# A change to a kernel

A Trainium2 kernel in raw Bass. Each change is traced through the code before it is run; then its result is given, and at the end why.

## The inputs

From the reference program:

~~~python
kernel_name = 'mk_xattn_seq_d1_seqx_r2_ba63a2'
_drawn_inputs = setup_inputs
def setup_inputs(seed: int=0):
    np.random.seed(seed)
    _w = jnp.asarray
    def _rec_inputs():
        import jax
        import jax.numpy as jnp
        _rk = jax.random.key(seed)
        x = -0.0003929 + 0.9999 * jax.random.normal(jax.random.fold_in(_rk, 1), (16, 512, 512), jnp.float32)
        _lenS = 512 - jax.random.randint(jax.random.fold_in(_rk, 7), (16,), 0, max(1, 512 // 4) + 1, jnp.int32)
        _lenS2 = 77 - jax.random.randint(jax.random.fold_in(_rk, 8), (16,), 0, max(1, 77 // 4) + 1, jnp.int32)
        _ctx_1024P = jax.random.normal(jax.random.fold_in(_rk, 11), (16, 16, 512), jnp.float32)
        _ctx_1024c = jax.random.dirichlet(jax.random.fold_in(_rk, 511), 0.3 * jnp.ones((16,), jnp.float32), (16, 77))
        _ctx_1024t = jnp.einsum('bsk,bkd->bsd', _ctx_1024c, _ctx_1024P)
        _ctx_1024t = _ctx_1024t * jax.lax.rsqrt(jnp.mean(jnp.square(_ctx_1024t)) + 1e-12) * 0.953939
        ctx_1024 = 2.81802e-05 + 1.00001 * (_ctx_1024t + 0.3 * jax.random.normal(jax.random.fold_in(_rk, 611), (16, 77, 512), jnp.float32))
        _validS = jnp.arange(512)[None, :] < _lenS[:, None]
        _validS2 = jnp.arange(77)[None, :] < _lenS2[:, None]
        _causal = jnp.tril(jnp.ones((512, 512), dtype=bool))
        mask_BxS_ff1 = jnp.where(jnp.ones((16, 512), dtype=bool), 1.0, 0.0).astype(jnp.float32)
        return (x, ctx_1024, mask_BxS_ff1)
    x, ctx_1024, mask_BxS_ff1 = _rec_inputs()
    def _L0_xattn_setup():
        import jax, jax.numpy as jnp
        import numpy as np
        B, L, D = (8, 1024, 512)
        key = jax.random.key(seed)
        ks = jax.random.split(key, 12)
        s = 1.0 / np.sqrt(D)
        return {'q': jax.random.normal(ks[0], (B, L, D), jnp.float32), 'k': jax.random.normal(ks[1], (B, L, D), jnp.float32), 'v': jax.random.normal(ks[2], (B, L, D), jnp.float32), 'mask': jnp.ones((B, L), jnp.float32), 'Wq': jax.random.normal(ks[3], (D, D), jnp.float32) * s, 'bq': jnp.zeros((D,), jnp.float32), 'Wk': jax.random.normal(ks[4], (D, D), jnp.float32) * s, 'bk': jnp.zeros((D,), jnp.float32), 'Wv': jax.random.normal(ks[5], (D, D), jnp.float32) * s, 'bv': jnp.zeros((D,), jnp.float32), 'Wg': jax.random.normal(ks[6], (2 * D, D), jnp.float32) * (1.0 / np.sqrt(2 * D)), 'bg': jnp.zeros((D,), jnp.float32)}
    _L0_xattn_all = _L0_xattn_setup()
    _L0_xattn_in = {k: v for k, v in _L0_xattn_all.items() if k in ('Wq', 'bq', 'Wk', 'bk', 'Wv', 'bv', 'Wg', 'bg')}
    del _L0_xattn_all
    return {'x': x, 'ctx_1024': ctx_1024, 'mask_BxS_ff1': mask_BxS_ff1, 'L0_xattn_Wq': _L0_xattn_in['Wq'], 'L0_xattn_bq': _L0_xattn_in['bq'], 'L0_xattn_Wk': _L0_xattn_in['Wk'], 'L0_xattn_bk': _L0_xattn_in['bk'], 'L0_xattn_Wv': _L0_xattn_in['Wv'], 'L0_xattn_bv': _L0_xattn_in['bv'], 'L0_xattn_Wg': _L0_xattn_in['Wg'], 'L0_xattn_bg': _L0_xattn_in['bg']}
def setup_inputs(seed=0):
    import zlib
    import numpy as np
    out = dict(_drawn_inputs(seed))
    spreads = {'L0_xattn_bq': (0.0, 0.551),
     'L0_xattn_bk': (0.0, 0.8),
     'L0_xattn_bv': (0.0, 0.1),
     'L0_xattn_bg': (0.0, 0.654)}
    factors = {}
    for name, (base, spread) in spreads.items():
        noise = np.random.default_rng([zlib.crc32(name.encode()), seed]).standard_normal(out[name].shape)
        drawn = base * np.exp(spread * noise) if base else spread * noise
        out[name] = jnp.asarray(drawn.astype(out[name].dtype))
    for name, factor in factors.items():
        out[name] = (out[name] * factor).astype(out[name].dtype)
    return out
~~~

## The kernel

This version passes the check below. Parts that the changes do not touch are left out, as marked.

~~~python
from contextlib import ExitStack
import concourse.bass as bass
import concourse.mybir as mybir
from concourse.alu_op_type import AluOpType as ALU
F32 = mybir.dt.float32
F32R = mybir.dt.float32r
ACT = mybir.ActivationFunctionType
AX = mybir.AxisListType
P = 128
B, L, D = 16, 512, 512
S = 77
SP = S + 1
C = D // P
T = L // P
HI, LO = 0, 1
SCALE = float(D) ** -0.5
NT = B * T
# ... lines 18 to 23 stand in the diff
TOP = 3 * Q
DUP = S - (TOP - S)
K_B = TOP + DUP - Q
SB_ORDER = [12, 13, 14, 15] + list(range(12))
PRODUCTS = [(HI, HI), (HI, LO), (LO, HI)]
JOBS = [("g", c) for c in range(C)] + [("wqg", c) for c in range(C)]
JOBS += [("mt", m * C + c) for m in range(MB) for c in range(C)]
JOBS.insert(-1, ("v", 0))
for _k in range(1, KT + 1):
    JOBS += [("vT", _k - 1)]
    JOBS += [("v", _k)] if _k < KT else []
    JOBS += [("vg", _k - 1)]
# ... lines 36 to 42 stand in the diff
    return max(m for m in range(NJ) if bank_of(m) == i) + 1
BASE = 16640
# ... lines 45 to 51 stand in the diff
G0 = V0 + 4096
H0 = G0 + 3 * 2048
def build(nc, io):
    with ExitStack() as es:
        es.enter_context(nc.sbuf_tensor("slab", [P, 53120], F32))
        def sb(name, at, shape, dt=F32):
# ... lines 58 to 66 stand in the diff
        wg1 = sb("wg1", A0 + 8192, [P, 2, C, D], F32R)
        mt = sb("mt", A0, [P, 2, C, KEYS], F32R)
# ... lines 69 to 83 stand in the diff
        wg1T_raw = sb("wg1T_raw", F0, [P, C, D])
        wg2_raw = sb("wg2_raw", F0 + 2048, [P, C, D])
        v_st = [sb(f"v_st{i}", V0 + i * 2048, [P, 2, 2 * D], F32R) for i in range(2)]
        out_sb = sb("out_sb", V0, [P, T, D])
        tanh_sb = sb("tanh_sb", V0 + 2048, [P, 2, D])
        prod_sb = sb("prod_sb", V0 + 3072, [P, 2, D])
        wqT_raw, wkT_raw, wg1_raw = (sb(n, G0 + i * 2048, [P, C, D]) for i, n in enumerate(("wqT_raw", "wkT_raw", "wg1_raw")))
        wq_rows, wv_raw, wk_rows = (sb(n, G0 + i * 2048, [P, C, D]) for i, n in enumerate(("wq_rows", "wv_raw", "wk_rows")))
        ctx_rows = [sb(f"ctx_rows{i}", G0 + i * 2048, [S, 4, D]) for i in range(3)] + [sb("ctx_rows3", F0, [S, 4, D])]
        x_raw = sb("x_raw", G0, [P, C, L])
        x_rows = [sb(f"x_rows{i}", G0 + (i + 1) * 2048, [P, T, D]) for i in range(2)]
        v_f = sb("v_f", H0, [P, D])
        bq_row = sb("bq_row", H0, [P, D])
        vg_f = sb("vg_f", H0 + 512, [P, D])
        bk_row = sb("bk_row", H0 + 512, [P, D])
        btot_pc = sb("btot_pc", H0 + 512, [P, D])
        bv_row = sb("bv_row", H0 + 1024, [P, D])
        btot_row = sb("btot_row", H0 + 1536, [P, D])
        u_row = sb("u_row", H0 + 2048, [P, D])
        dot_tmp = sb("dot_tmp", H0 + 2560, [P, D])
# ... lines 104 to 110 stand in the diff
        gb_c = sb("gb_c", H0 + 3376, [P, C])
        bg_c = sb("bg_c", H0 + 3384, [P, C])
# ... lines 113 to 118 stand in the diff
        wg1_in, ctxT_in = ([sem(f"{w}_in{c}") for c in range(C)] for w in ("wg1", "ctxT"))
        wq_rows_in, wk_rows_in, wg1T_in, wv_in, wg2_in = (sem(n) for n in ("wq_rows_in", "wk_rows_in", "wg1T_in", "wv_in", "wg2_in"))
        ctx_in = [sem(f"ctx_in{i}") for i in range(4)]
        brow_in, bv_in, bg_in, mask_in = sem("brow_in"), sem("bv_in"), sem("bg_in"), sem("mask_in")
        u_out, u_in, gb_out, gb_in = sem("u_out"), sem("u_in"), sem("gb_out"), sem("gb_in")
        v_stored, vg_stored = ([sem(f"{v}_stored{i}") for i in range(2)] for v in ("v", "vg"))
        vext_in = [sem(f"vext_in{i}") for i in range(2)]
        xT_in = [sem(f"xT_in{c}") for c in range(C)]
        x_in = [[sem(f"x_in{i}{h}") for h in range(T // 2)] for i in range(2)]
        stored = [sem(f"stored{t}") for t in range(T)]
        zeros_made = sem("zeros_made")
        ident_zeroed, ident_made, half_made = sem("ident_zeroed"), sem("ident_made"), sem("half_made")
        qk_hi, qk_lo, wg1_hi, wg1_lo = sem("qk_hi"), sem("qk_lo"), sem("wg1_hi"), sem("wg1_lo")
        ctxT_hi, ctxT_lo = sem("ctxT_hi"), sem("ctxT_lo")
        wv_hi, wv_lo, wg2_hi, wg2_lo = sem("wv_hi"), sem("wv_lo"), sem("wg2_hi"), [sem(f"wg2_lo{i}") for i in range(2)]
        job_done, job_hi, job_drained = sem("job_done"), sem("job_hi"), sem("job_drained")
# ... lines 135 to 146 stand in the diff
            + [("gb", c) for c in range(C)] + [("sb", b) for b in SB_ORDER])}
        HALVED = {s: n + 1 for n, s in enumerate(s for s in JOBS if s[0] in ("g", "wqg", "mt", "vT"))}
        x_v = io["x"].rearrange("b (t p) d -> b t p d", p=P)
        out_v = io["out"].rearrange("b (t p) d -> b t p d", p=P)
        def f32(ap):
            return ap.bitcast(F32)
        def row(ap):
            return ap.rearrange("(a n) -> a n", a=1).broadcast_to([P, D])
        def mcols(m):
            return slice((m // C) * MCOLS, (m // C + 1) * MCOLS)
        block = es.enter_context(nc.Block())
        @block.sync
        def _(sync):
# ... lines 160 to 168 left out
            sync.wait_ge(qk_lo, 2 * C)
# ... lines 170 to 201 left out
            def load_xT(b, chunks=range(C)):
                for c in chunks:
                    sync.dma_start(x_raw[:, c], io["xT"][b, :, c]).then_inc(xT_in[c], 16)
# ... lines 205 to 212 left out
            def load_vext(b):
                i, r = b % 2, b * SP
                sync.dma_start(f32(v_ext[i][0:S, 0, :]), v_dram[r:r + S, HI, :]).then_inc(vext_in[i], 16)
                sync.dma_start(f32(v_ext[i][0:S, 1, :]), v_dram[r:r + S, HI, :]).then_inc(vext_in[i], 16)
                sync.dma_start(f32(v_ext[i][S:TOP, 0, :]), v_dram[r + DUP:r + S, LO, :]).then_inc(vext_in[i], 16)
                sync.dma_start(f32(v_ext[i][TOP:P, 0, :]), v_dram[r:r + Q, LO, :]).then_inc(vext_in[i], 16)
                sync.dma_start(f32(v_ext[i][S:K_B, 1, :]), v_dram[r + DUP - (K_B - S):r + DUP, LO, :]).then_inc(vext_in[i], 16)
# ... lines 220 to 223 left out
            for k in range(KT):
                if k == KT - 1:
                    sync.wait_ge(job_done, J["v", KT - 1] + 1)
# ... lines 227 to 235 left out
                    load_xT(0, (2, 3))
                if k == 6:
                    sync.wait_ge(dots_made, DOT["sb", 7] + 1)
# ... lines 239 to 245 stand in the diff
                load_rows(1, h)
            wait_stored(KT)
            for b in range(B):
                if 1 <= b < B - 1:
                    sync.wait_ge(attn_done, b * T)
                    load_vext(b + 1)
                if b + 2 < B:
                    sync.wait_ge(xT_lo, (b + 2) * C)
                    load_xT(b + 2)
                for t in range(T):
                    sync.wait_ge(out_made, b * T + t + 1)
                    sync.dma_start(out_v[b, t], out_sb[:, t, :]).then_inc(stored[t], 16)
                    if t % 2 and b + 2 < B:
                        load_rows(b + 2, t // 2)
            for t in range(T):
                sync.wait_ge(stored[t], 16 * B)
        @block.tensor
        def _(pe):
            def products(ps, lhs, rhs, chunks=range(C)):
                for c in chunks:
                    for n, (s, m) in enumerate(PRODUCTS):
                        last = pe.matmul(ps, lhs(s, c), rhs(m, c), start=(c == 0 and n == 0), stop=(c == C - 1 and n == 2))
                return last
            def bank_free(n):
                if before_in_bank(n):
                    pe.wait_ge(job_drained, before_in_bank(n))
# ... lines 272 to 277 left out
            for c in range(C):
                for n, (s, m) in enumerate(PRODUCTS):
                    if n == 0:
                        pe.wait_ge(qk_hi, 2 * c + 2)
                    else:
                        pe.wait_ge(qk_lo, 2 * c + n)
                    for cc in range(C):
                        last = pe.matmul(bank[bank_of(J["g", cc])][:, :], wkT[:, s, c, cc * P:(cc + 1) * P], wqT[:, m, c, :],
                                         start=(c == 0 and n == 0), stop=(c == C - 1 and n == 2))
                        if c == C - 1 and n == 2:
                            last.then_inc(job_done, 1)
            for k in range(C):
                ps = ps_of(("wqg", k))
                for c in range(C):
                    if k == 0:
                        pe.wait_ge(wg1_lo, c + 1)
                    last = products(ps[:, :], lambda s, c: wqT[:, s, c, k * P:(k + 1) * P], lambda s, c: wg1[:, s, c, :], (c,))
                last.then_inc(job_done, 1)
            def value(k):
                n = KROWS[k]
                ps = ps_of(("v", k))
                if k == 0:
                    pe.wait_ge(wv_lo, C)
                products(ps[0:n, :], lambda s, c: ctxT[:, s, c, k * P:k * P + n], lambda s, c: wv[:, s, c, :]).then_inc(job_done, 1)
            for m in range(MB * C):
                k = m % C
                if m == MB * C - 1:
                    value(0)
                ps = ps_of(("mt", m))
                if m == 0:
                    pe.wait_ge(job_drained, J["g", C - 1] + 1)
                for c in range(C):
                    if m == 0:
                        pe.wait_ge(ctxT_lo, c + 1)
                    last = products(ps[:, 0:MCOLS], lambda s, c: g_s[:, s, c, k * P:(k + 1) * P],
                                    lambda s, c: ctxT[:, s, c, mcols(m)], (c,))
                last.then_inc(job_done, 1)
            def turn_v(k):
                n = KROWS[k]
                ps = ps_of(("vT", k))
                pe.wait_ge(job_drained, J["v", k] + 1)
# ... lines 319 to 412 stand in the diff
                act.activation(dst, src, ACT.Copy).then_inc(made, 1)
            def job_hi_of(step, dst, src):
                act.wait_ge(job_done, J[step] + 1)
                act.activation(dst, src, ACT.Copy).then_inc(job_hi, 1)
            def xT_hi_of(b):
# ... lines 418 to 426 stand in the diff
                act.wait_ge(qk_in[c], 32)
                hi(wqT[:, HI, c], wqT_raw[:, c], qk_hi)
                hi(wkT[:, HI, c], wkT_raw[:, c], qk_hi)
            for c in range(C):
                act.wait_ge(wg1_in[c], 16)
                hi(wg1[:, HI, c], wg1_raw[:, c], wg1_hi)
            for c in range(C):
                job_hi_of(("g", c), g_s[:, HI, c], bank[bank_of(J["g", c])][:, :])
            for c in range(C):
# ... lines 436 to 442 stand in the diff
                act.wait_ge(job_drained, J["v", k] + 1)
                if k >= 2:
                    act.wait_ge(v_stored[k % 2], 16 * (k // 2))
                hi(v_st[k % 2][0:n, HI, 0:D], v_f[0:n, :], v_hi)
            for m in range(MB * C):
                k = m % C
                if m == MB * C - 1:
                    v_hi_of(0)
                act.wait_ge(job_done, J["mt", m] + 1)
                act.activation(mt[:, HI, k, mcols(m)], bank[bank_of(J["mt", m])][:, 0:MCOLS], ACT.Identity,
                               bias=wqbk_c[:, k:k + 1]).then_inc(job_hi, 1)
                if m == 2:
                    act.wait_ge(wv_in, 16)
                    for c in range(C):
                        hi(wv[:, HI, c], wv_raw[:, c], wv_hi)
            def vT_hi_of(k):
                n = KROWS[k]
                ps = bank[bank_of(J["vT", k])][:, :].rearrange("p (c k) -> p c k", c=C)
                job_hi_of(("vT", k), vT[k % 2][:, HI, :, 0:n], ps[:, :, 0:n])
            vT_hi_of(0)
            act.wait_ge(wg2_in, 16)
            act.wait_ge(job_done, J["mt", MB * C - 1] + 1)
            for c in range(C):
                hi(wg2[:, HI, c], wg2_raw[:, c], wg2_hi)
            for k in range(KT + 1):
                if k >= 2:
                    vT_hi_of(k - 1)
                if k == KT - 1:
                    act.wait_ge(xT_lo, C)
                    for c in range(C):
                        act.dma_start(x_raw[:, c], io["xT"][1, :, c]).then_inc(xT_in[c], 16)
                if 1 <= k < KT:
                    v_hi_of(k)
                if k == 7:
                    act.wait_ge(dots_made, DOT["sb", 15] + 1)
# ... lines 478 to 524 stand in the diff
                dve.wait_ge(sem_, value)
                dve.tensor_tensor(dst, src, f32(hi_), ALU.subtract).then_inc(made, 1)
            def job_lo_of(step, dst, src, hi_):
                dve.wait_ge(job_hi, HALVED[step])
                dve.tensor_tensor(dst, src, f32(hi_), ALU.subtract).then_inc(job_drained, 1)
            def dot(name, rows, row_, col):
                if DOT[name]:
                    dve.wait_ge(dots_made, DOT[name])
                dve.tensor_tensor_reduce(dot_tmp[0:rows.shape[0], :], rows, row_, 1.0, 0.0, ALU.mult, ALU.add, col).then_inc(dots_made, 1)
            def ctx_dot(b):
                if b == SB_ORDER[0]:
# ... lines 536 to 550 stand in the diff
                    dve.wait_ge(v_hi, k)
                    dve.wait_ge(v_lo, k)
                dve.wait_ge(job_done, J["v", k] + 1)
                dve.tensor_tensor(v_f[0:n, :], bank[bank_of(J["v", k])][0:n, :], bv_row[0:n, :], ALU.add).then_inc(job_drained, 1)
            dve.memset(zeros[:, :], 0.0).then_inc(zeros_made, 1)
            for c in range(C):
                lo(wqT[:, LO, c], wqT_raw[:, c], wqT[:, HI, c], qk_hi, 2 * c + 1, qk_lo)
                lo(wkT[:, LO, c], wkT_raw[:, c], wkT[:, HI, c], qk_hi, 2 * c + 2, qk_lo)
            for c in range(C):
                lo(wg1[:, LO, c], wg1_raw[:, c], wg1[:, HI, c], wg1_hi, c + 1, wg1_lo)
            for c in range(C):
                job_lo_of(("g", c), g_s[:, LO, c], bank[bank_of(J["g", c])][:, :], g_s[:, HI, c])
# ... lines 563 to 569 stand in the diff
            for c in range(C):
                dot(("wqbk", c), wq_rows[:, c], bk_row[:, :], wqbk_c[:, c:c + 1])
            dve.wait_ge(dots_made, DOT["wqbk", C - 1] + 1)
            for m in range(MB * C):
                k = m % C
                if m == MB * C - 1:
                    dve.wait_ge(bv_in, 16)
                    add_bv(0)
                dve.wait_ge(job_hi, HALVED["mt", m])
                dve.scalar_tensor_tensor(mt[:, LO, k, mcols(m)], bank[bank_of(J["mt", m])][:, 0:MCOLS], wqbk_c[:, k:k + 1],
                                         f32(mt[:, HI, k, mcols(m)]), ALU.add, ALU.subtract).then_inc(job_drained, 1)
# ... lines 581 to 591 left out
                if m == 10:
                    dve.wait_ge(dots_made, DOT["gb", C - 1] + 1)
                    dve.tensor_tensor(btot_c[:, :], gb_c[:, :], bg_c[:, :], ALU.add).then_inc(btot_made, 1)
                    dve.wait_ge(mask_in, 16)
                    dve.tensor_scalar(half_mask[:, :], mask_c[:, :], 0.5, None, ALU.mult).then_inc(half_made, 1)
            for k in range(KT + 1):
                if k >= 1:
                    n = KROWS[k - 1]
                    ps = bank[bank_of(J["vT", k - 1])][:, :].rearrange("p (c k) -> p c k", c=C)
                    job_lo_of(("vT", k - 1), vT[(k - 1) % 2][:, LO, :, 0:n], ps[:, :, 0:n], vT[(k - 1) % 2][:, HI, :, 0:n])
                if k == 1:
                    for c in range(0, C, 2):
                        lo(wg2[:, LO, c], wg2_raw[:, c], wg2[:, HI, c], wg2_hi, c + 1, wg2_lo[0])
                if 1 <= k <= B // 2:
                    ctx_dot(SB_ORDER[2 * k - 2])
                if 1 <= k < KT:
# ... lines 608 to 618 stand in the diff
                        dve.wait_ge(gb_in, 16)
                        dve.tensor_copy(btot_row[:, :].rearrange("p (c k) -> p c k", c=C),
                                        btot_pc[:, :].rearrange("p (k c) -> p c k", c=C)).then_inc(btot_turned, 1)
# ... lines 622 to 624 left out
                        dve.wait_ge(vg_lo, k - 1)
                    dve.wait_ge(job_done, J["vg", k - 1] + 1)
# ... lines 627 to 658 stand in the diff
                    dve.wait_ge(stored[t], b * 16)
                elif t == 0:
# ... lines 661 to 685 stand in the diff
                pool.tensor_tensor(dst, src, f32(hi_), ALU.subtract).then_inc(made, 1)
            def xT_lo_of(b, chunks=range(C)):
# ... lines 688 to 697 stand in the diff
            def v_lo_of(k):
                n = KROWS[k]
                pool.wait_ge(v_hi, k + 1)
                lo(v_st[k % 2][0:n, LO, 0:D], v_f[0:n, :], v_st[k % 2][0:n, HI, 0:D], v_lo)
            v_lo_of(0)
            for c in range(1, C, 2):
                pool.wait_ge(wg2_hi, c + 1)
                lo(wg2[:, LO, c], wg2_raw[:, c], wg2[:, HI, c], wg2_lo[1])
# ... lines 706 to 719 stand in the diff
    from concourse.bass_utils import run_bass_kernel_spmd
    def chunks(w):
# ... lines 722 to 725 left out
    ctx_p = np.concatenate([ctx, np.zeros((B, 1, D), ctx.dtype)], axis=1).reshape(KEYS, D)
    laid = {
        "x": np.ascontiguousarray(x),
        "xT": np.ascontiguousarray(x.transpose(0, 2, 1).reshape(B, C, P, L).transpose(0, 2, 1, 3)),
        "ctx": np.ascontiguousarray(ctx.reshape(B, S, C, P).transpose(0, 1, 3, 2).reshape(B, S, D)),
        "ctxT": chunks(ctx_p.T),
        "mask": np.ascontiguousarray(np.asarray(inputs["mask_BxS_ff1"]).reshape(B * T, P).T),
        "wqT": chunks(wq.T), "wq": chunks(wq), "wkT": chunks(wk.T), "wk": chunks(wk), "wv": chunks(wv),
        "wg1": chunks(wg[0:D]), "wg2": chunks(wg[D:2 * D]), "wg1T": chunks(wg[0:D].T),
        "bq": np.ascontiguousarray(bq), "bk": np.ascontiguousarray(bk), "bv": np.ascontiguousarray(bv),
        "bg": np.ascontiguousarray(bg.reshape(C, P).T),
# ... lines 737 to 739 left out
    for name, a in laid.items():
        arrays[f"in_{name}"] = a
        io[name] = nc.dram_tensor(f"in_{name}", a.shape, mybir.dt.from_np(a.dtype), kind="ExternalInput").ap()
# ... lines 743 to 746 left out
~~~

## The check

Each version is built for the chip and then run in the instruction-level simulator with its race detector on. The run must end, and the outputs must be finite and agree with the reference within bounds. A version can fail by a data race, a semaphore race, a deadlock, NaN or inf, wrong values, a read of memory that it has not written, or a refusal by the build. The simulator fills memory that was never written with NaN and refuses most reads of bytes that still belong to an earlier tile. The race detector takes semaphore waits and drains, with what follows from them, as order. Queue order serves between TensorE's matmuls and transposes, except in the row-tile case below; on another engine it does not order a compute instruction's write after an earlier compute instruction's read, whatever the distance. It also counts as data races, when nothing orders them, two engines on one PSUM bank and 32-partition quadrant, reads included; two matmuls from different row tiles of one tiling mode into one bank and quadrant; and two Pool instructions in which different Q7 cores both read or both write the same 16 partitions, the cores being counted from each operand's start partition. A wait on an engine's compute instruction covers its earlier compute instructions. Most reads of SBUF or PSUM bytes last written under another tensor's name are refused, padding included.

## Change 1, to the kernel above

~~~diff
--- before.py
+++ after.py
@@ -18,6 +18,9 @@
 KEYS = B * SP
 KT = -(-KEYS // P)
 KROWS = [min(P, KEYS - k * P) for k in range(KT)]
+HK = SP // 2
+HN = HK + 1 + D // 2
+OUT_OF_SIGHT = -1e30
 MB = 3
 MCOLS = KEYS // MB
 Q = 32
@@ -36,7 +39,7 @@
 J = {s: n for n, s in enumerate(JOBS)}
 NJ = len(JOBS)
 def bank_of(n):
-    return n if n < 2 * C else (n - NJ) % 5
+    return n if n < 2 * C else (0, 1, 2, 3, 6)[(n - NJ) % 5]
 def before_in_bank(n):
     return max([m for m in range(n) if bank_of(m) == bank_of(n)], default=-1) + 1
 def last_in_bank(i):
@@ -45,7 +48,7 @@
 A0 = 0
 B0 = 3 * 4096
 C0 = B0 + 4096
-D0 = C0 + 4096
+D0 = C0 + 2 * 2 * C * HN
 E0 = D0 + 2 * C * KEYS
 F0 = E0 + 4096
 V0 = F0 + 4096
@@ -58,9 +61,11 @@
             return nc.alloc_sbuf_tensor_at(name, shape, dt, offset=BASE + 4 * at)
         def sem(name):
             return es.enter_context(nc.semaphore(name))
-        bank = [es.enter_context(nc.psum_tensor(f"bank{i}", [P, 512], F32)) for i in range(8)]
-        gate_ps, attn_ps, sT_ps, score_ps, turn_ps = bank[0:3], bank[3:5], bank[5], bank[6], bank[7]
+        psum = es.enter_context(nc.psum_tensor("psum", [P, 8, 512], F32))
+        bank = [psum[:, i, :] for i in range(8)]
+        main_ps, vgate_ps, attn_ps, turn_ps = [psum[:, 4:6], psum[:, 0:2]], bank[2:4], bank[6], bank[7]
         u_dram = nc.dram_tensor("u_dram", [2, D], F32, kind="Internal").ap()
+        sb_dram = nc.dram_tensor("sb_dram", [SP, B], F32, kind="Internal").ap()
         v_dram = nc.dram_tensor("v_dram", [KEYS, 2, 2 * D], F32, kind="Internal").ap()
         wkT = sb("wkT", A0, [P, 2, C, D], F32R)
         wqT = sb("wqT", A0 + 4096, [P, 2, C, D], F32R)
@@ -69,15 +74,16 @@
         vT = [sb(f"vT{i}", A0 + 2 * C * KEYS + i * 1024, [P, 2, C, P], F32R) for i in range(2)]
         g_s = sb("g_s", B0, [P, 2, C, D], F32R)
         wg2 = sb("wg2", B0, [P, 2, C, D], F32R)
-        wqg = sb("wqg", C0, [P, 2, C, D], F32R)
+        ws = [sb("ws0", C0, [P, 2, C, 2, HN], F32R), sb("ws1", A0 + 2 * C * KEYS, [P, 2, C, 2, HN], F32R)]
         ctxT = sb("ctxT", D0, [P, 2, C, KEYS], F32R)
         zeros = sb("zeros", D0, [P, D], mybir.dt.bfloat16)
         v_ext = [sb(f"v_ext{i}", D0 + i * 2048, [P, 2, 2 * D], F32R) for i in range(2)]
         wT = sb("wT", D0 + 4096, [P, 2, L], F32R)
-        sT = sb("sT", D0 + 5120, [S, L])
-        shifted = sb("shifted", D0 + 5632, [P, T, S])
-        expd = sb("expd", D0 + 5952, [P, T, S])
-        prob = sb("prob", D0 + 6272, [P, T, P])
+        sb_row = sb("sb_row", D0 + 5120, [P, 2, HK, B])
+        sc = sb("sc", D0 + 6368, [P, 2, 2, HK])
+        expd = sb("expd", D0 + 6528, [P, 2, SP])
+        prob = sb("prob", D0 + 6688, [P, 2, P])
+        gx = sb("gx", D0 + 6944, [P, 3, D])
         wv = sb("wv", E0, [P, 2, C, D], F32R)
         xT = [sb("xT0", F0, [P, 2, C, L], F32R), sb("xT1", E0, [P, 2, C, L], F32R)]
         ctxT_raw = sb("ctxT_raw", F0, [P, C, KEYS])
@@ -104,7 +110,7 @@
         ident = sb("ident", H0 + 3072, [P, P])
         mask_c = sb("mask_c", H0 + 3200, [P, NT])
         half_mask = sb("half_mask", H0 + 3264, [P, NT])
-        sb_c = sb("sb_c", H0 + 3328, [S, B])
+        sb_c = sb("sb_c", H0 + 3328, [SP, B])
         sb_dot = sb("sb_dot", H0 + 3344, [S, B])
         wqbk_c = sb("wqbk_c", H0 + 3360, [P, C])
         u_c = sb("u_c", H0 + 3368, [P, C])
@@ -113,6 +119,7 @@
         btot_c = sb("btot_c", H0 + 3392, [P, C])
         bqbk = sb("bqbk", H0 + 3400, [P, 1])
         rowmax = sb("rowmax", H0 + 3408, [P, T])
+        negmax = sb("negmax", H0 + 3432, [P, T])
         rowsum = sb("rowsum", H0 + 3416, [P, T])
         rinv = sb("rinv", H0 + 3424, [P, T])
         qk_in = [sem(f"qk_in{c}") for c in range(C)]
@@ -135,12 +142,14 @@
         v_hi, v_lo, vg_hi, vg_lo = sem("v_hi"), sem("v_lo"), sem("vg_hi"), sem("vg_lo")
         dots_made, btot_made, btot_turned, sb_made = sem("dots_made"), sem("btot_made"), sem("btot_turned"), sem("sb_made")
         xT_hi, xT_lo = sem("xT_hi"), sem("xT_lo")
-        sT_done, sT_made, scores_done = sem("sT_done"), sem("sT_made"), sem("scores_done")
-        max_made, shift_made, exp_made = sem("max_made"), sem("shift_made"), sem("exp_made")
-        sum_made, rinv_made, prob_made = sem("sum_made"), sem("rinv_made"), sem("prob_made")
-        prob_twice, turned = sem("prob_twice"), sem("turned")
-        wT_zeroed, wTa_made, wTb_made, wT_lo = sem("wT_zeroed"), sem("wTa_made"), sem("wTb_made"), sem("wT_lo")
-        gate_done, attn_done = sem("gate_done"), sem("attn_done")
+        ws_cleared, ws_copied, mt_placed = sem("ws_cleared"), sem("ws_copied"), sem("mt_placed")
+        sb_filled, sb_out, sb_in = sem("sb_filled"), sem("sb_out"), sem("sb_in")
+        main_done, sc_made, gx_made = sem("main_done"), sem("sc_made"), sem("gx_made")
+        max_made, negmax_made, exp_made, rinv_made = sem("max_made"), sem("negmax_made"), sem("exp_made"), sem("rinv_made")
+        prob_made, turned = sem("prob_made"), sem("turned")
+        wT_zeroed, wT_hi, wT_dup, wT_lo = sem("wT_zeroed"), sem("wT_hi"), sem("wT_dup"), sem("wT_lo")
+        vgate_done, pre_made = sem("vgate_done"), sem("pre_made")
+        attn_done = sem("attn_done")
         tanh_made, prod_made, out_made = sem("tanh_made"), sem("prod_made"), sem("out_made")
         DOT = {n: i for i, n in enumerate(
             [("bqbk", 0)] + [("wqbk", c) for c in range(C)] + [("u", c) for c in range(C)]
@@ -239,7 +248,12 @@
                     load_rows(0, 0)
                 if k == 7:
                     load_rows(0, 1)
+            sync.wait_ge(sb_made, 1)
+            sync.dma_start(sb_dram, sb_c[:, :]).then_inc(sb_out, 16)
             store_vg(KT - 1)
+            sync.wait_ge(sb_out, 16)
+            sync.dma_start(sb_row[:, :, :, :].rearrange("p h k b -> p (h k b)"),
+                           sb_dram.rearrange("(a k) b -> a (k b)", a=1).broadcast_to([P, KEYS])).then_inc(sb_in, 16)
             load_vext(1)
             sync.wait_ge(dots_made, DOT["sb", 11] + 1)
             for h in range(T // 2):
@@ -319,94 +333,78 @@
                 for c in range(C):
                     last = pe.transpose(ps[:, c * P:c * P + n], v_f[0:n, c * P:(c + 1) * P], ident[0:n, 0:n])
                 last.then_inc(job_done, 1)
-            def scores_T(b):
-                pe.wait_ge(xT_lo, b * C + C)
-                if b == 0:
-                    pe.wait_ge(job_drained, max(last_in_bank(5), J["mt", MB * C - 1] + 1))
+            def main(n, chunks):
+                b, q = n // T, slice(n % T * P, (n % T + 1) * P)
+                ps = main_ps[n % 2]
+                if chunks[0] == 0:
+                    pe.wait_ge(xT_lo, (b + 1) * C)
+                    pe.wait_ge(mt_placed, b + 1)
+                    if n == 0:
+                        pe.wait_ge(job_drained, max(last_in_bank(4), last_in_bank(5)))
+                    elif n == 1:
+                        pe.wait_ge(job_drained, max(last_in_bank(0), last_in_bank(1)))
+                    else:
+                        pe.wait_ge(gx_made, n - 1)
+                for c in chunks:
+                    for s, m in PRODUCTS:
+                        for h in range(2):
+                            last = pe.matmul(ps[:, h, 0:HN], xT[b % 2][:, s, c, q], ws[b % 2][:, m, c, h, :],
+                                             start=(c == 0 and (s, m) == PRODUCTS[0]), stop=(c == C - 1 and (s, m) == PRODUCTS[2]))
+                if chunks[-1] == C - 1:
+                    last.then_inc(main_done, 1)
+            def turn_probs(n):
+                pe.wait_ge(prob_made, 3 * (n + 1))
+                if n == 0:
+                    pe.wait_ge(job_drained, last_in_bank(7))
                 else:
-                    pe.wait_ge(sT_made, b)
-                products(sT_ps[0:S, :], lambda s, c: mt[:, s, c, b * SP:b * SP + S], lambda s, c: xT[b % 2][:, s, c, :]).then_inc(sT_done, 1)
-            def turn_scores(b):
-                pe.wait_ge(sT_made, b + 1)
-                if b == 0:
+                    pe.wait_ge(wT_lo, n)
+                t = n % T
+                pe.transpose(turn_ps[:, t * P:(t + 1) * P], prob[:, n % 2, :], ident[:, :]).then_inc(turned, 1)
+            def attend(n):
+                b, q = n // T, slice(n % T * P, (n % T + 1) * P)
+                v = v_ext[b % 2]
+                pe.wait_ge(wT_dup, n + 1)
+                pe.wait_ge(wT_lo, n + 1)
+                if n % T == 0:
+                    pe.wait_ge(vext_in[b % 2], 80 * (b // 2 + 1))
+                if n >= 2:
+                    pe.wait_ge(pre_made, n - 1)
+                else:
+                    pe.wait_ge(job_drained, last_in_bank(2 + n))
+                ps = vgate_ps[n % 2]
+                pe.matmul(ps[:, :], wT[:, 0, q], v[:, 0, D:2 * D], start=True, stop=False)
+                pe.matmul(ps[:, :], wT[0:K_B, 1, q], v[0:K_B, 1, D:2 * D], start=False, stop=True).then_inc(vgate_done, 1)
+                if n:
+                    pe.wait_ge(prod_made, n)
+                else:
                     pe.wait_ge(job_drained, last_in_bank(6))
-                else:
-                    pe.wait_ge(shift_made, b)
-                for t in range(T):
-                    last = pe.transpose(score_ps[:, t * S:(t + 1) * S], sT[:, t * P:(t + 1) * P], ident[0:S, 0:S])
-                last.then_inc(scores_done, 1)
+                pe.matmul(attn_ps[:, :], wT[:, 0, q], v[:, 0, 0:D], start=True, stop=False)
+                pe.matmul(attn_ps[:, :], wT[0:K_B, 1, q], v[0:K_B, 1, 0:D], start=False, stop=True).then_inc(attn_done, 1)
             for k in range(1, KT + 1):
                 turn_v(k - 1)
                 if k < KT:
                     value(k)
                 else:
-                    scores_T(0)
+                    main(0, range(0, C // 2))
                 n = KROWS[k - 1]
                 ps = ps_of(("vg", k - 1))
                 pe.wait_ge(job_drained, J["vT", k - 1] + 1)
                 for c in range(C):
                     if k == 1:
                         pe.wait_ge(wg2_lo[c % 2], c // 2 + 1)
-                    if c == C // 2 and k == KT:
-                        turn_scores(0)
                     last = products(ps[0:n, :], lambda s, c: vT[(k - 1) % 2][:, s, c, 0:n], lambda s, c: wg2[:, s, c, :], (c,))
                 last.then_inc(job_done, 1)
-            def gate_main(b, t, chunks=range(C)):
-                n, q = b * T + t, slice(t * P, (t + 1) * P)
-                if chunks[0] == 0:
-                    if n >= 3:
-                        pe.wait_ge(tanh_made, n - 2)
-                    else:
-                        pe.wait_ge(job_drained, last_in_bank(n))
-                for c in chunks:
-                    for s, m in PRODUCTS:
-                        pe.matmul(gate_ps[n % 3][:, :], xT[b % 2][:, s, c, q], wqg[:, m, c, :],
-                                  start=(c == 0 and (s, m) == PRODUCTS[0]), stop=False)
-            def turn_probs(b):
-                pe.wait_ge(prob_made, b + 1)
-                pe.wait_ge(prob_twice, 2 * (b + 1))
-                if b == 0:
-                    pe.wait_ge(job_drained, last_in_bank(7))
-                else:
-                    pe.wait_ge(wTb_made, b)
-                    pe.wait_ge(wT_lo, b)
-                for t in range(T):
-                    last = pe.transpose(turn_ps[:, t * P:(t + 1) * P], prob[:, t, :], ident[:, :])
-                last.then_inc(turned, 1)
-            def attend(b, t):
-                n, q, v = b * T + t, slice(t * P, (t + 1) * P), v_ext[b % 2]
-                if t == 0:
-                    pe.wait_ge(wTa_made, b + 1)
-                    pe.wait_ge(wTb_made, b + 1)
-                    pe.wait_ge(wT_lo, b + 1)
-                    pe.wait_ge(vext_in[b % 2], 80 * (b // 2 + 1))
-                ps = gate_ps[n % 3]
-                pe.matmul(ps[:, :], wT[:, 0, q], v[:, 0, D:2 * D], start=False, stop=False)
-                pe.matmul(ps[:, :], wT[0:K_B, 1, q], v[0:K_B, 1, D:2 * D], start=False, stop=True).then_inc(gate_done, 1)
-                if n >= 2:
-                    pe.wait_ge(prod_made, n - 1)
-                else:
-                    pe.wait_ge(job_drained, last_in_bank(3 + n))
-                ps = attn_ps[n % 2]
-                pe.matmul(ps[:, :], wT[:, 0, q], v[:, 0, 0:D], start=True, stop=False)
-                pe.matmul(ps[:, :], wT[0:K_B, 1, q], v[0:K_B, 1, 0:D], start=False, stop=True).then_inc(attn_done, 1)
-            for b in range(B):
-                more = b + 1 < B
-                gate_main(b, 0)
-                gate_main(b, 1, range(0, 1))
-                turn_probs(b)
-                gate_main(b, 1, range(1, C))
-                attend(b, 0)
-                gate_main(b, 2)
-                attend(b, 1)
-                if more:
-                    scores_T(b + 1)
-                attend(b, 2)
-                gate_main(b, 3, range(0, C // 2))
-                if more:
-                    turn_scores(b + 1)
-                gate_main(b, 3, range(C // 2, C))
-                attend(b, 3)
+            for n in range(NT + 2):
+                if 0 < n < NT:
+                    main(n, range(0, C // 2))
+                if n >= 2:
+                    attend(n - 2)
+                if n < NT:
+                    main(n, range(C // 2, C - 1))
+                if 1 <= n <= NT:
+                    turn_probs(n - 1)
+                if n < NT:
+                    main(n, range(C - 1, C))
         @block.scalar
         def _(act):
             def hi(dst, src, made):
@@ -418,9 +416,6 @@
                 for c in range(C):
                     act.wait_ge(xT_in[c], 16 * (b + 1))
                     act.activation(xT[b % 2][:, HI, c], x_raw[:, c], ACT.Copy).then_inc(xT_hi, 1)
-            def exps(b):
-                act.wait_ge(shift_made, b + 1)
-                act.activation(expd[:, :, :], shifted[:, :, :], ACT.Exp, scale=SCALE).then_inc(exp_made, 1)
             for c in range(C):
                 act.dma_start(wkT_raw[:, c], io["wkT"][:, c]).then_inc(qk_in[c], 16)
             for c in range(C):
@@ -436,7 +431,7 @@
                 act.wait_ge(ctxT_in[c], 16)
                 hi(ctxT[:, HI, c], ctxT_raw[:, c], ctxT_hi)
             for c in range(C):
-                job_hi_of(("wqg", c), wqg[:, HI, c], bank[bank_of(J["wqg", c])][:, :])
+                job_hi_of(("wqg", c), ws[0][:, HI, c, :, HK + 1:HN], bank[bank_of(J["wqg", c])].rearrange("p (h n) -> p h n", h=2))
             act.wait_ge(dots_made, DOT["wqbk", C - 1] + 1)
             def v_hi_of(k):
                 n = KROWS[k]
@@ -478,47 +473,56 @@
                     for i in range(2):
                         act.wait_ge(wg2_lo[i], C // 2)
                     xT_hi_of(0)
-                if k == KT:
-                    exps(0)
                 if k >= 1:
                     n = KROWS[k - 1]
                     act.wait_ge(job_drained, J["vg", k - 1] + 1)
                     if k - 1 >= 2:
                         act.wait_ge(vg_stored[(k - 1) % 2], 16 * ((k - 1) // 2))
                     hi(v_st[(k - 1) % 2][0:n, HI, D:2 * D], vg_f[0:n, :], vg_hi)
-            def high_probs(b):
-                act.wait_ge(turned, b + 1)
-                if b == 0:
+            def x_part(n):
+                act.wait_ge(main_done, n + 1)
+                act.wait_ge(sc_made, n + 1)
+                if n >= 3:
+                    act.wait_ge(tanh_made, n - 2)
+                act.activation(gx[:, n % 3, :].rearrange("p (h n) -> p h n", h=2), main_ps[n % 2][:, :, HK + 1:HN], ACT.Copy).then_inc(gx_made, 1)
+            def exps(n):
+                act.wait_ge(negmax_made, n + 1)
+                if n >= 2:
+                    act.wait_ge(prob_made, 3 * (n - 1))
+                act.activation(expd[:, n % 2, :], sc[:, n % 2, :, :].rearrange("p h k -> p (h k)"), ACT.Exp, bias=negmax[:, n % T:n % T + 1],
+                               scale=SCALE, accum_out=rowsum[:, n % T:n % T + 1]).then_inc(exp_made, 1)
+            def high_probs(n):
+                q = slice(n % T * P, (n % T + 1) * P)
+                act.wait_ge(turned, n + 1)
+                if n < T:
                     act.wait_ge(wT_zeroed, 1)
                 else:
-                    act.wait_ge(attn_done, b * T)
-                act.activation(wT[:, 0, :], turn_ps[:, :], ACT.Copy).then_inc(wTa_made, 1)
-                act.wait_ge(wTa_made, b + 1)
-                act.activation(wT[TOP:P, 1, :], wT[Q:2 * Q, 0, :], ACT.Copy).then_inc(wTb_made, 1)
-            def tanh_tile(b, t):
-                n = b * T + t
-                act.wait_ge(gate_done, n + 1)
+                    act.wait_ge(attn_done, n - T + 1)
+                act.activation(wT[:, 0, q], turn_ps[:, q], ACT.Copy).then_inc(wT_hi, 1)
+                act.wait_ge(wT_hi, n + 1)
+                act.activation(wT[TOP:P, 1, q], wT[Q:2 * Q, 0, q], ACT.Copy).then_inc(wT_dup, 1)
+            def tanh_tile(n):
+                act.wait_ge(pre_made, n + 1)
                 if n >= 2:
                     act.wait_ge(prod_made, n - 1)
-                if n < 2:
+                else:
                     for i in range(2):
                         act.wait_ge(v_stored[i], 16 * ((KT + 1 - i) // 2))
                         act.wait_ge(vg_stored[i], 16 * ((KT + 1 - i) // 2))
-                act.activation(tanh_sb[:, n % 2, :], gate_ps[n % 3][:, :], ACT.Tanh, scale=0.5).then_inc(tanh_made, 1)
-            for b in range(B):
-                more = b + 1 < B
-                if b == 0:
-                    high_probs(b)
-                if more:
-                    xT_hi_of(b + 1)
-                if b:
-                    high_probs(b)
-                tanh_tile(b, 0)
-                tanh_tile(b, 1)
-                tanh_tile(b, 2)
-                if more:
-                    exps(b + 1)
-                tanh_tile(b, 3)
+                act.activation(tanh_sb[:, n % 2, :], gx[:, n % 3, :], ACT.Tanh, scale=0.5).then_inc(tanh_made, 1)
+            for n in range(1, NT + 2):
+                if n <= NT:
+                    x_part(n - 1)
+                    exps(n - 1)
+                if n < NT and n // T + 1 < B:
+                    b, c = n // T + 1, n % T
+                    act.wait_ge(main_done, (b - 1) * T)
+                    act.wait_ge(xT_in[c], 16 * (b + 1))
+                    act.activation(xT[b % 2][:, HI, c], x_raw[:, c], ACT.Copy).then_inc(xT_hi, 1)
+                if n >= 2:
+                    tanh_tile(n - 2)
+                if n <= NT:
+                    high_probs(n - 1)
         @block.vector
         def _(dve):
             def lo(dst, src, hi_, sem_, value, made):
@@ -536,15 +540,6 @@
                     dve.wait_ge(u_in, 16)
                 dve.wait_ge(ctx_in[b // 4], 16)
                 dot(("sb", b), ctx_rows[b // 4][:, b % 4, :], u_row[0:S, :], sb_dot[:, b:b + 1])
-            def add_sb(b):
-                dve.wait_ge(sT_done, b + 1)
-                dve.tensor_scalar(sT[:, :], sT_ps[0:S, :], sb_c[:, b:b + 1], None, ALU.add).then_inc(sT_made, 1)
-            def softmax_max(b):
-                sc = score_ps[:, 0:T * S].rearrange("p (t k) -> p t k", t=T)
-                dve.wait_ge(scores_done, b + 1)
-                dve.tensor_reduce(rowmax[:, :], sc, AX.X, ALU.max).then_inc(max_made, 1)
-                dve.wait_ge(max_made, b + 1)
-                dve.tensor_tensor(shifted[:, :, :], sc, rowmax[:, :].unsqueeze(2).broadcast_to([P, T, S]), ALU.subtract).then_inc(shift_made, 1)
             def add_bv(k):
                 n = KROWS[k]
                 if k:
@@ -563,7 +558,8 @@
             for c in range(C):
                 lo(ctxT[:, LO, c], ctxT_raw[:, c], ctxT[:, HI, c], ctxT_hi, c + 1, ctxT_lo)
             for c in range(C):
-                job_lo_of(("wqg", c), wqg[:, LO, c], bank[bank_of(J["wqg", c])][:, :], wqg[:, HI, c])
+                job_lo_of(("wqg", c), ws[0][:, LO, c, :, HK + 1:HN], bank[bank_of(J["wqg", c])].rearrange("p (h n) -> p h n", h=2),
+                          ws[0][:, HI, c, :, HK + 1:HN])
             dve.wait_ge(brow_in, 32)
             dot(("bqbk", 0), bq_row[:, :], bk_row[:, :], bqbk[:, 0:1])
             dve.wait_ge(wq_rows_in, 16)
@@ -608,11 +604,6 @@
                     add_bv(k)
                 if 1 <= k <= B // 2:
                     ctx_dot(SB_ORDER[2 * k - 1])
-                if k == KT:
-                    add_sb(0)
-                    dve.wait_ge(job_done, J["v", KT - 1] + 1)
-                    dve.memset(f32(wT[2 * Q:TOP, 1, :]), 0.0).then_inc(wT_zeroed, 1)
-                    softmax_max(0)
                 if k >= 1:
                     n = KROWS[k - 1]
                     if k == 1:
@@ -627,32 +618,47 @@
                     dve.tensor_tensor(vg_f[0:n, :], bank[bank_of(J["vg", k - 1])][0:n, :], btot_row[0:n, :], ALU.add).then_inc(job_drained, 1)
                 if k == KT - 1:
                     dve.wait_ge(dots_made, DOT["sb", SB_ORDER[-1]] + 1)
-                    dve.tensor_scalar(sb_c[:, :], sb_dot[:, :], bqbk[0:S, 0:1], None, ALU.add).then_inc(sb_made, 1)
-                    dve.wait_ge(sb_made, 1)
-            def softmax_rest(b):
-                dve.wait_ge(exp_made, b + 1)
-                dve.tensor_reduce(rowsum[:, :], expd[:, :, :], AX.X, ALU.add).then_inc(sum_made, 1)
-                dve.wait_ge(sum_made, b + 1)
-                dve.reciprocal(rinv[:, :], rowsum[:, :]).then_inc(rinv_made, 1)
-                dve.wait_ge(rinv_made, b + 1)
-                if b:
-                    dve.wait_ge(turned, b)
-                dve.tensor_tensor(prob[:, :, 0:S], expd[:, :, :], rinv[:, :].unsqueeze(2).broadcast_to([P, T, S]), ALU.mult).then_inc(prob_made, 1)
-                dve.tensor_tensor(prob[:, :, S:TOP], expd[:, :, DUP:S], rinv[:, :].unsqueeze(2).broadcast_to([P, T, TOP - S]), ALU.mult).then_inc(prob_twice, 1)
-                dve.tensor_tensor(prob[:, :, TOP:P], expd[:, :, 0:Q], rinv[:, :].unsqueeze(2).broadcast_to([P, T, Q]), ALU.mult).then_inc(prob_twice, 1)
-            def low_probs(b):
-                dve.wait_ge(wTa_made, b + 1)
-                dve.tensor_tensor(wT[0:S, 1, :], turn_ps[0:S, :], f32(wT[0:S, 0, :]), ALU.subtract).then_inc(wT_lo, 1)
-            def product(b, t):
-                n = b * T + t
+                    dve.memset(sb_c[:, :], OUT_OF_SIGHT).then_inc(sb_filled, 1)
+                    dve.wait_ge(sb_filled, 1)
+                    dve.tensor_scalar(sb_c[0:S, :], sb_dot[:, :], bqbk[0:S, 0:1], None, ALU.add).then_inc(sb_made, 1)
+            def softmax_max(n):
+                b, i, t = n // T, n % 2, slice(n % T, n % T + 1)
+                dve.wait_ge(main_done, n + 1)
+                if n == 0:
+                    dve.wait_ge(sb_in, 16)
+                elif n >= 2:
+                    dve.wait_ge(exp_made, n - 1)
+                dve.tensor_tensor(sc[:, i, :, :], main_ps[i][:, :, 0:HK], sb_row[:, :, :, b], ALU.add).then_inc(sc_made, 1)
+                dve.wait_ge(sc_made, n + 1)
+                dve.tensor_reduce(rowmax[:, t], sc[:, i, :, :].rearrange("p h k -> p (h k)"), AX.X, ALU.max).then_inc(max_made, 1)
+                dve.wait_ge(max_made, n + 1)
+                dve.tensor_scalar(negmax[:, t], rowmax[:, t], -SCALE, None, ALU.mult).then_inc(negmax_made, 1)
+            def softmax_rest(n):
+                i, t = n % 2, slice(n % T, n % T + 1)
+                dve.wait_ge(exp_made, n + 1)
+                dve.reciprocal(rinv[:, t], rowsum[:, t]).then_inc(rinv_made, 1)
+                dve.wait_ge(rinv_made, n + 1)
+                if n >= 2:
+                    dve.wait_ge(turned, n - 1)
+                for to, at in ((slice(0, S), slice(0, S)), (slice(S, TOP), slice(DUP, S)), (slice(TOP, P), slice(0, Q))):
+                    dve.tensor_scalar(prob[:, i, to], expd[:, i, at], rinv[:, t], None, ALU.mult).then_inc(prob_made, 1)
+            def low_probs(n):
+                q = slice(n % T * P, (n % T + 1) * P)
+                dve.wait_ge(wT_hi, n + 1)
+                dve.tensor_tensor(wT[0:S, 1, q], turn_ps[0:S, q], f32(wT[0:S, 0, q]), ALU.subtract).then_inc(wT_lo, 1)
+            def gate(n):
+                dve.wait_ge(vgate_done, n + 1)
+                dve.wait_ge(gx_made, n + 1)
+                dve.tensor_tensor(gx[:, n % 3, :], vgate_ps[n % 2][:, :], gx[:, n % 3, :], ALU.add).then_inc(pre_made, 1)
+            def product(n):
                 dve.wait_ge(tanh_made, n + 1)
                 dve.wait_ge(attn_done, n + 1)
                 if n >= 2:
                     dve.wait_ge(out_made, n - 1)
-                dve.scalar_tensor_tensor(prod_sb[:, n % 2, :], tanh_sb[:, n % 2, :], 1.0, attn_ps[n % 2][:, :],
+                dve.scalar_tensor_tensor(prod_sb[:, n % 2, :], tanh_sb[:, n % 2, :], 1.0, attn_ps[:, :],
                                          ALU.add, ALU.mult).then_inc(prod_made, 1)
-            def output(b, t):
-                n = b * T + t
+            def output(n):
+                b, t = n // T, n % T
                 dve.wait_ge(prod_made, n + 1)
                 dve.wait_ge(x_in[b % 2][t // 2], 16 * (b // 2 + 1))
                 if b:
@@ -661,25 +667,20 @@
                     dve.wait_ge(half_made, 1)
                 dve.scalar_tensor_tensor(out_sb[:, t, :], prod_sb[:, n % 2, :], half_mask[:, n:n + 1],
                                          x_rows[b % 2][:, t, :], ALU.mult, ALU.add).then_inc(out_made, 1)
-            softmax_rest(0)
+            dve.wait_ge(job_done, J["v", KT - 1] + 1)
+            dve.memset(f32(wT[2 * Q:TOP, 1, :]), 0.0).then_inc(wT_zeroed, 1)
             dve.wait_ge(wT_zeroed, 1)
-            for b in range(B):
-                more = b + 1 < B
-                low_probs(b)
-                product(b, 0)
-                output(b, 0)
-                product(b, 1)
-                output(b, 1)
-                if more:
-                    add_sb(b + 1)
-                product(b, 2)
-                if more:
-                    softmax_max(b + 1)
-                output(b, 2)
-                if more:
-                    softmax_rest(b + 1)
-                product(b, 3)
-                output(b, 3)
+            for n in range(1, NT + 2):
+                if n <= NT:
+                    softmax_max(n - 1)
+                    softmax_rest(n - 1)
+                if n >= 2:
+                    gate(n - 2)
+                if n <= NT:
+                    low_probs(n - 1)
+                if n >= 2:
+                    product(n - 2)
+                    output(n - 2)
         @block.gpsimd
         def _(pool):
             def lo(dst, src, hi_, made):
@@ -688,10 +689,18 @@
                 for c in chunks:
                     pool.wait_ge(xT_hi, b * C + c + 1)
                     lo(xT[b % 2][:, LO, c], x_raw[:, c], xT[b % 2][:, HI, c], xT_lo)
+            def place_mt(b):
+                if b >= 2:
+                    pool.wait_ge(main_done, (b - 1) * T)
+                pool.tensor_copy(ws[b % 2][:, :, :, :, 0:HK].rearrange("p s c h k -> p (s c) h k"),
+                                 mt[:, :, :, b * SP:(b + 1) * SP].rearrange("p s c (h k) -> p (s c) h k", h=2)).then_inc(mt_placed, 1)
             pool.memset(ident[:, :], 0.0).then_inc(ident_zeroed, 1)
             pool.wait_ge(ident_zeroed, 1)
             pool.affine_select(out=ident[:, :], in_=ident[:, :], compare_op=ALU.not_equal, fill=1.0, base=0,
                                pattern=[[-1, P]], channel_multiplier=1).then_inc(ident_made, 1)
+            pool.wait_ge(ident_made, 1)
+            pool.wait_ge(qk_lo, 2 * C)
+            pool.memset(f32(ws[0][:, :, :, :, 0:HK + 1]), 0.0).then_inc(ws_cleared, 1)
             for c in range(C):
                 pool.wait_ge(wv_hi, c + 1)
                 lo(wv[:, LO, c], wv_raw[:, c], wv[:, HI, c], wv_lo)
@@ -706,14 +715,27 @@
             for k in range(KT + 1):
                 if 1 <= k < KT:
                     v_lo_of(k)
+                if k == 3:
+                    pool.wait_ge(job_drained, J["mt", MB * C - 1] + 1)
+                    pool.wait_ge(ws_cleared, 1)
+                    place_mt(0)
                 if k in (7, 8):
                     xT_lo_of(0, range((k - 7) * C // 2, (k - 6) * C // 2))
                 if k >= 1:
                     n = KROWS[k - 1]
                     pool.wait_ge(vg_hi, k)
                     lo(v_st[(k - 1) % 2][0:n, LO, D:2 * D], vg_f[0:n, :], v_st[(k - 1) % 2][0:n, HI, D:2 * D], vg_lo)
+            pool.wait_ge(job_done, NJ)
+            pool.memset(f32(ws[1][:, :, :, :, 0:HK + 1]), 0.0).then_inc(ws_cleared, 1)
+            for s in range(2):
+                pool.tensor_copy(ws[1][:, s, :, :, HK + 1:HN], ws[0][:, s, :, :, HK + 1:HN]).then_inc(ws_copied, 1)
+            pool.wait_ge(ws_cleared, 2)
+            pool.wait_ge(ws_copied, 2)
+            place_mt(1)
             for b in range(1, B):
                 xT_lo_of(b)
+                if b + 1 < B:
+                    place_mt(b + 1)
 def kernel(**inputs):
     import numpy as np
     import concourse.bacc as bacc
~~~

### Trace

1. The diff, hunk by hunk.
- Constants: `HK`=39, `HN`=296, `OUT_OF_SIGHT`. `bank_of` now cycles through banks 0, 1, 2, 3, 6. `D0` moves.
- PSUM: one `psum` tensor. Main uses banks 4-5 and 0-1, vgate 2-3, attn 6, turn 7. `sb_dram` is new.
- SBUF: `ws` replaces `wqg`. `sb_row`, `sc`, `expd`, `prob`, `gx` are laid at D0. `sb_c` grows to 78 rows and `negmax` is new.
- Semaphores: the new set for the per-tile pipeline.
- Sync: `sb_c` goes through DRAM to `sb_row`.
- PE: `main`, `turn_probs`, `attend` per tile.
- ACT: `x_part`, `exps`, `high_probs`, `tanh_tile`, with the xT high halves spread over the loop.
- DVE: per-tile softmax, `gate`, `product`, `output`.
- Pool: `place_mt`, the clears and the copies of `ws`.

2. Space. `C0`=16384, `D0`=16384+4736=21120, `E0`=31104, `F0`=35200, `V0`=39296, `G0`=43392, `H0`=49536. `negmax` ends at H0+3436=52972, below 53120. Counted from `BASE`, the slab's 53120 words end at byte 16640+212480=229120, and 224 KiB is 229376. Inside D0, `sb_row` ends at 6368, `sc` at 6524, `expd` at 6684, `prob` at 6944 and `gx` at 8480, below 9984. Nothing overlaps there.

3. Banks. NJ = 8+13+29 = 50, so job n≥8 takes entry n%5. Jobs 45 to 49 take banks 0, 1, 2, 3, 6, while banks 4, 5, 7 end with jobs 4, 5, 7. `main(0)` waits for 6 drained, `main(1)` for 47, `attend(0)` for 48 and 50, `attend(1)` for 49. The early start of `main(0)` beside vg9 (bank 6) is therefore in separate banks. The two halves h each open their own bank with `start`, so neither clears the other's bits.

4. Could DVE and ACT meet on a main bank? `x_part(n)` waits `sc_made` n+1, which follows DVE's read, and `main(n)` for n≥2 waits `gx_made` n-1, after ACT's read. Bank 7: PE waits `wT_lo` n, DVE's read waits `wT_hi` n+1. Bank 6: PE waits `prod_made` n. All are ordered.

5. Does `sb_row` land on live `ctxT`? Sync waited `job_done` for v9 at k=9, so the last `ctxT` read is over. DVE memsets 78 rows of `sb_c`, waits `sb_filled`, then writes 77 rows. Sync waits `sb_made`, stores, waits `sb_out` 16 and loads 78·16=1248 values in (h k b) order, matching `sb_row[:, :, :, b]`. The pad key gets -1e30 and exponentiates to 0. Closed.

6. `ws[0]`: Pool clears columns 0 to 39, while ACT and DVE fill 40 to 295. `place_mt(0)` waits `job_drained` 21, which covers mt11 in both halves. `ws[1]` spans words 9984 to 14720, over `vT` and part of `wg2`. Pool waits `job_done` 50 before clearing it, and PE's reads of both are finished. `place_mt(1)` waits `ws_cleared` 2 and `ws_copied` 2. `place_mt(b)` for b≥2 waits `main_done` (b-1)·4, the end of batch b-2. These orders hold.

7. Softmax and probabilities: `expd` is reused after `prob_made` 3(n-1), `prob` after `turned` n-1, and `sc` after `exp_made` n-1. `prob` is covered by 0:77, 77:96, 96:128. `wT` slot 1 rows 64:96 are zeroed before `low_probs` rewrites 0:77, and ACT writes 96:128. The [P,1] values pass through waits, as the Trainium skill's VectorE page demands for a same-engine read-after-write.

8. Who makes the high half of `xT[1]` for batch 1? The old ACT loop called `xT_hi_of(b + 1)`, four chunks. The new loop is `for n in range(1, NT + 2)` with `b, c = n // T + 1, n % T`. First trips: n=1 gives b=1, c=1; n=2 gives c=2; n=3 gives c=3; n=4 gives b=2, c=0. The pair b=1, c=0 belongs to n=0, which the loop never reaches. A middle batch is whole: n=28 to 31 gives b=8, c=0 to 3. The last, b=15, takes n=56 to 59.

9. Does another line supply chunk 0? ACT calls `xT_hi_of(0)` once at k=7, which serves batch 0 in `xT[0]`. At k=9 ACT only loads `x_raw` for batch 1 by DMA. The ACT block has no omitted lines. Pool writes only `LO`. `xT[1][:, HI, 0]`, words E0 to E0+512, is therefore never written under its own name; those bytes hold `wv` HI chunk 0.

10. Consumer. After `place_mt(1)` Pool runs `xT_lo_of(1)`. For c=0, `pool.wait_ge(xT_hi, b * C + c + 1)` asks for 5. Batch 0 gave 4, and n=1 (chunk 1) makes it 5, so the wait passes. Can n=1 be reached? It needs `main_done` 1 and `main(0)` needs only batch 0, `mt_placed` 1 and old drains. `exps(0)` gets its `negmax` once `sb_in` arrives, and `xT_in[1]` 32 comes from ACT's own DMA. So it is reached. Pool then subtracts `xT[1][:, HI, 0]` from `x_raw[:, 0]`: a read of bytes last written as `wv`.

11. What follows if that read were let through? `xT_hi` reaches 4+3=7. Pool's c=3 wants 8, whose next increment is n=4, behind `xT_in[0]` ≥ 48. That load is sync's `load_xT(2)`, behind `xT_lo` ≥ 8, which needs Pool's c=3. The cycle closes, and PE's `main(4)` waits for `xT_lo` 8 as well. A hang follows, but later than Pool's chunk-0 read.

12. Weighing: layout, banks and handoffs hold. The skipped n=0 trip leaves batch 1 chunk 0 without a high half. Its first effect, on every schedule, should be Pool's read of `wv`'s bytes under `xT1`'s name. The deadlock of step 11 is the second effect and the main alternative, should that refusal not stop the run. The forecast is a refused stale read.

Verdict before the run: it reads memory that it has not written, or goes out of bounds (chance of passing: 3 in 100).

### Result

The version read memory that it had not written, or went out of bounds.

~~~text
RuntimeError: Attempt to read data for sbuf tensor xT1_71 (id: 29) accessed memory that's potentially conflicting with
  - wv_69 (line 61, 
~~~

## Trying a fix

Steps 8 to 10 found this fault: the message's xT1_71 is `xT[1]`, whose chunk 0 high half ACT never writes, and wv_69 is `wv`, the bytes' last writer; the message is cut after "line 61". A repair must supply the conversion of batch 1 chunk 0, which an n=0 trip would make.

~~~diff
--- before.py
+++ after.py
@@ -511,6 +511,6 @@
                         act.wait_ge(vg_stored[i], 16 * ((KT + 1 - i) // 2))
                 act.activation(tanh_sb[:, n % 2, :], gx[:, n % 3, :], ACT.Tanh, scale=0.5).then_inc(tanh_made, 1)
-            for n in range(1, NT + 2):
-                if n <= NT:
+            for n in range(NT + 2):
+                if 1 <= n <= NT:
                     x_part(n - 1)
                     exps(n - 1)
@@ -522,5 +522,5 @@
                 if n >= 2:
                     tanh_tile(n - 2)
-                if n <= NT:
+                if 1 <= n <= NT:
                     high_probs(n - 1)
         @block.vector
~~~

Trip n=0 now fills batch 1 chunk 0, so `xT_hi` value 5 means chunk 0 and batch 1 ends at 8. ACT has by then waited `job_drained` 50, after all reads of `wv`, and `xT_in[0]` 32 comes from its own DMA. The guards keep `x_part` and `high_probs` off tile -1. No space changes. The per-tile handoffs after tile 0 ran for the first time only now, so a hidden race or wrong value is the remaining risk; a pass is likelier. Chance of passing: 85 in 100.

The patched version passed the check.

The run confirms that trip n=0 cures the fault; the patched version was not run on a chip. It gives up no part of the change, but in ACT's program order one conversion now precedes `x_part(0)`. "never writes" is true of batch 1: trip n=8, for batch 3, would write that half. "ran for the first time only now" is not shown: `main` of tiles 1 to 3 did not need Pool's chunk.

## Why change 1 failed

The rule that decides the case comes from the check: most reads of SBUF or PSUM bytes last written under another tensor's name are refused. Before the change `xT_hi_of(b + 1)` wrote all four chunks, so each count of `xT_hi` stood for the chunk that Pool assumed. By the code a chip would also be harmed (not run): chunk 0's low part would come from `wv` bytes, and the hang of step 11 would follow.

The trace in hindsight. The forecast was right. Step 8 decided it by running the first trips, and steps 9 and 10 followed the missing chunk to Pool's read; these steps hold. The recounts hold too: 50 jobs, `xT_hi` 5 for Pool's first wait and 7 at its stop, `xT_in[0]` 48 and `xT_lo` 8 in the cycle. The result settles which effect is reported first. The deadlock of step 11 has the same cause and is not in the patched version, where n=0 writes batch 1 chunk 0, n=3 brings `xT_hi` to 8 and Pool can finish the batch. The passing run, whose patch touches only the loop's range and its two guards, also bears out for the simulator the layout, bank and handoff checks of steps 2 to 7.

To carry over. When a whole-batch helper is spread over the trips of a per-tile loop, list the (batch, chunk) pairs of the first and last trips, because a counting semaphore cannot tell the consumer which chunk raised it.
